# A change to a kernel

A Trainium2 kernel in raw Bass. Each change is traced through the code before it is run; then its result is given, and at the end why.

## The inputs

From the reference program:

~~~python
kernel_name = 'mk_xattn_ffn_d2_seqx_r8_354c93'
~~~

The reference program's inputs, by name, type and shape:

~~~text
x: float32 [8, 256, 128]
ctx_1024: float32 [8, 512, 128]
mask_Bx1x1xS2_ff0: float32 [8, 1, 1, 512]
L0_xattn_wq: float32 [128, 128]
L0_xattn_bq: float32 [128]
L0_xattn_wk: float32 [128, 128]
L0_xattn_bk: float32 [128]
L0_xattn_wv: float32 [128, 128]
L0_xattn_bv: float32 [128]
L0_xattn_wo: float32 [128, 128]
L0_xattn_bo: float32 [128]
L0_ffn_gate_w: float32 [32, 128]
L0_ffn_gate_bias: float32 [32]
L0_ffn_expert_gate: float32 [32, 64, 128]
L0_ffn_expert_up: float32 [32, 64, 128]
L0_ffn_expert_down: float32 [32, 128, 64]
L0_ffn_shared_gate: float32 [128, 128]
L0_ffn_shared_up: float32 [128, 128]
L0_ffn_shared_down: float32 [128, 128]
L1_xattn_Wq: float32 [128, 128]
L1_xattn_bq: float32 [128]
L1_xattn_Wk: float32 [128, 128]
L1_xattn_bk: float32 [128]
L1_xattn_Wv: float32 [128, 128]
L1_xattn_bv: float32 [128]
L1_xattn_Wo: float32 [128, 128]
L1_xattn_bo: float32 [128]
L1_ffn_router_DE: float32 [128, 8]
L1_ffn_w1_eDF: float32 [8, 128, 352]
L1_ffn_w3_eDF: float32 [8, 128, 352]
L1_ffn_w2_eFD: float32 [8, 352, 128]
L1_ffn_ws1_DF: float32 [128, 352]
L1_ffn_ws3_DF: float32 [128, 352]
L1_ffn_ws2_FD: float32 [352, 128]
~~~

## The kernel

This version passes the check below. Parts that the changes do not touch are left out, as marked.

~~~python
import math
from contextlib import ExitStack
import concourse.bass as bass
from concourse import mybir
FP32 = mybir.dt.float32
F32R = mybir.dt.float32r
BF16 = mybir.dt.bfloat16
I32 = mybir.dt.int32
ALU = mybir.AluOpType
ACT = mybir.ActivationFunctionType
AX = mybir.AxisListType
P = 128
B, SQ, SK, D, H = 8, 256, 512, 128, 16
LAYERS = 2
HD = D // H
PAIRS = H // 2
T = B * SQ
TT = T // P
QT = SQ // P
KC = SK // P
STEPS = PAIRS * QT
EPS = 1e-5
SCALE = 1.0 / math.sqrt(HD)
TERMS = [(0, 0), (0, 1), (0, 2), (1, 0), (1, 1), (2, 0)]
RUNS = [(0, 0, 3), (1, 3, 2), (2, 5, 1)]
HALF = 64
# ... lines 27 to 29 left out
VC = HD + 1
# ... lines 31 to 41 left out
for _name, _width in (("groups_before", GROUPS * GROUPS), ("precedence", E1), ("full_tiles", TT),
                      ("experts_before", E1 * E1), ("tile", TILES), ("token", TT)):
# ... lines 44 to 52 stand in the diff
        self.engine, self.passed = engine, {}
    def wait_ge(self, sem, value):
        if value > self.passed.get(sem.name, 0):
            self.engine.wait_ge(sem, value)
            self.passed[sem.name] = value
def k_dmas(n):
    return 16 * sum(4 if m < B else 2 for m in range(n % 3, n + 1, 3))
def q_dmas(n):
# ... lines 61 to 73 stand in the diff
    blk, place = m // UNITS, m % UNITS
# ... lines 75 to 77 left out
def build(nc, A, out):
    stack = ExitStack()
    with stack:
        def sem(name):
            return stack.enter_context(nc.semaphore(name))
        def sbuf(name, shape, dt, scope=stack):
            return scope.enter_context(nc.sbuf_tensor(name, shape, dt))
# ... lines 85 to 93 left out
        wnat = sbuf("wnat", [P, 5, D], FP32)
# ... lines 95 to 113 left out
        down1 = sbuf("down1", [P, E1 + 1, 3, D], FP32)
# ... lines 115 to 124 stand in the diff
        xqT = sbuf("xqT", [P, 2, SQ], F32R, scope)
        kparts = sbuf("kparts", [P, 3, 2, SK], BF16, scope)
        qparts = sbuf("qparts", [P, 3, SQ], BF16, scope)
        vaug = sbuf("vaug", [P, 3 * KC, H * VC + 23], FP32, scope)
# ... lines 129 to 134 left out
        negmax = sbuf("negmax", [P, 2, H, QT], FP32, scope)
# ... lines 136 to 140 left out
        sel0 = sbuf("sel0", [96, EP, P], BF16, ffn0)
# ... lines 142 to 147 left out
        prob = sbuf("prob", [P, 2, 4, KC, SQ], FP32, scope)
# ... lines 149 to 166 left out
        gx = sbuf("gx", [P, TT, D + 1], FP32, ffn1)
# ... lines 168 to 175 stand in the diff
        q_terms = nc.dram_tensor("q_terms", (len(TERMS), P, SQ), BF16, kind="Internal").ap()
# ... lines 177 to 183 stand in the diff
        ld_m = [sem(f"ld_m{i}") for i in range(2)]
        ld_ffn, ld_sel, ld_empty = sem("ld_ffn"), sem("ld_sel"), sem("ld_empty")
# ... lines 186 to 193 left out
        ctx_hi, ctx_lo = sem("ctx_hi"), sem("ctx_lo")
        k_projected, k_roped, k_turned = sem("k_projected"), sem("k_roped"), sem("k_turned")
        k_hi, k_rest, k_rest1, k_mid, k_lo = sem("k_hi"), sem("k_rest"), sem("k_rest1"), sem("k_mid"), sem("k_lo")
        v_projected, v_set = sem("v_projected"), sem("v_set")
# ... lines 198 to 202 left out
        t_done, exp_done, pv_done, o_copied = sem("t_done"), sem("exp_done"), sem("pv_done"), sem("o_copied")
        o_turned, rsum_set, o_normed, o_norm_turned = sem("o_turned"), sem("rsum_set"), sem("o_normed"), sem("o_norm_turned")
# ... lines 205 to 227 left out
        def tensor_program():
# ... lines 229 to 233 left out
            def k_project(n):
                layer = n // B
                pe.wait_ge(aw_lo, layer + 1)
                pe.wait_ge(ctx_lo, n + 1)
                bank_free(M)
                three_products(bank[M], (aw[:, 1, 0, :], aw[:, 1, 1, :]), (ctxT[:, 0, :], ctxT[:, 1, :])).then_inc(k_projected, 1)
                left[M] = (k_roped, 2 * (n - B) + 1) if layer else (k_rest, n + 1)
            def k_project_rotated(n):
# ... lines 242 to 256 stand in the diff
# ... lines 257 to 274 left out
            def stacks_in(n):
                pe.wait_ge(ld_k[n % 3], k_dmas(n))
                pe.wait_ge(ld_q[n % 3], q_dmas(n))
                if n == 0:
                    pe.wait_ge(ld_ones, 192)
            def head_scores(to, n, step, r):
# ... lines 281 to 287 stand in the diff
# ... lines 288 to 295 left out
            def max_turn(n, half, m=M):
# ... lines 297 to 303 left out
# ... lines 304 to 310 stand in the diff
                for k in range(2):
                    for r in range(2):
                        rows = slice(HALF * r, HALF * r + STACK)
                        e = nc.tensor.matmul(bank[m + r][:, k * SQ:(k + 1) * SQ], kstack[n % 3][rows, g, (c + k) * P:(c + k + 1) * P],
# ... lines 315 to 345 stand in the diff
                for qt in range(QT):
                    e = nc.tensor.transpose(bank[m][:, qt * P:(qt + 1) * P], o_norm[:, qt, :], ident[:, :])
                e.then_inc(o_norm_turned, 1)
                left[m] = o_normT_copied, n + 1
# ... lines 350 to 357 left out
            def y_turn(n, m=M):
# ... lines 359 to 366 left out
                left[m] = xT_lo, n + 1
# ... lines 368 to 397 stand in the diff
                        if step == 6:
                            weights_turn(0, FREE)
# ... lines 400 to 411 stand in the diff
                for i in range(BT):
                    t = BT * blk + i
                    pe.wait_ge(xT_lo, t // QT + 1)
                    tok = slice(t * P, (t + 1) * P)
# ... lines 416 to 444 left out
            def ffn_0():
                for m in range(NB * UNITS):
# ... lines 447 to 467 left out
                    if m > 0:
# ... lines 469 to 478 stand in the diff
# ... lines 479 to 500 left out
                    if m == 39:
# ... lines 502 to 507 stand in the diff
# ... lines 508 to 571 left out
            def routed_down(j):
# ... lines 573 to 581 left out
                left[m] = rows_copied, i + 1
# ... lines 583 to 589 stand in the diff
                o_norm_turn(n)
# ... lines 591 to 639 left out
            x_turn(0, FREE)
# ... lines 641 to 653 stand in the diff
            nc.scalar.dma_start(ident[:, :], A["c_ident"]).then_inc(ld_ident, 16)
# ... lines 655 to 662 left out
            def split_weights(layer):
                kinds = 4 if layer else 2
                act.wait_ge(w_scaled, layer + 1)
                if layer:
# ... lines 667 to 675 stand in the diff
                if n < B:
                    act.wait_ge(k_projected, k_products(n))
                    nc.scalar.activation(hi, bank[M], ACT.Identity, bias=col[:, 1:2]).then_inc(k_hi, 1)
# ... lines 679 to 681 left out
            def split_k_rest(n):
                if n < B:
                    act.wait_ge(k_rest, n + 1)
                else:
                    act.wait_ge(k_rest1, n - B + 1)
                nc.scalar.activation(kparts[:, 1, n % 2, :], work[:, n // B, :], ACT.Copy).then_inc(k_mid, 1)
            def split_x(n, m=M):
                act.wait_ge(x_turned, n + 1)
                act.wait_ge(q_projected, n)
                nc.scalar.activation(xqT[:, 0, :], bank[m][:, 0:SQ], ACT.Copy).then_inc(xq_hi, 1)
# ... lines 692 to 699 left out
            def split_q_rest(n):
                if n < B:
                    act.wait_ge(q_rest, n + 1)
                else:
                    act.wait_ge(q_rest1, n - B + 1)
                nc.scalar.activation(qparts[:, 1, :], work[:, 2, SQ:2 * SQ], ACT.Copy).then_inc(q_mid, 1)
            def copy_max(n, half, m=M):
                act.wait_ge(max_turned, 2 * n + half + 1)
                act.wait_ge(ld_m[half], 32 * n)
                nc.scalar.activation(mT[:, half, :], bank[m].bitcast(BF16)[0:24, 0:SQ], ACT.Copy).then_inc(mT_copied, 1)
# ... lines 710 to 720 stand in the diff
# ... lines 721 to 723 left out
            def split_y(n, m=M):
                act.wait_ge(y_turned, n + 1)
                if n >= B:
                    act.wait_ge(u_done, NB * UNITS)
                cols = slice((n % B) * SQ, (n % B + 1) * SQ)
                nc.scalar.activation(xT[:, 0, cols], bank[m][:, 0:SQ], ACT.Copy).then_inc(xT_hi, 1)
# ... lines 730 to 753 stand in the diff
                        if step == 6:
                            copy_weights(0, FREE)
# ... lines 756 to 770 stand in the diff
# ... lines 771 to 784 left out
            def copy_sum_0(blk):
                act.wait_ge(d_done, UNITS * (blk + 1))
# ... lines 787 to 793 stand in the diff
# ... lines 794 to 805 left out
# ... lines 806 to 813 stand in the diff
                        split_y(B - 1, SIDE)
# ... lines 815 to 832 left out
                    if m == 37:
                        split_k(B + 1)
# ... lines 835 to 840 stand in the diff
# ... lines 841 to 870 left out
            def ffn_1():
# ... lines 872 to 874 left out
                act.wait_ge(t_done, STEPS * n)
# ... lines 876 to 884 stand in the diff
# ... lines 885 to 917 left out
            split_k(0)
# ... lines 919 to 924 stand in the diff
# ... lines 925 to 928 left out
        def vector_program():
# ... lines 930 to 963 left out
            def rest_of_k(n):
                ve.wait_ge(w_scaled, 1)
                ve.wait_ge(k_hi, n + 1)
                ve.wait_ge(k_lo, n)
                nc.vector.scalar_tensor_tensor(work[:, 0, :], bank[M], col[:, 1:2], kparts[:, 0, n % 2, :], ALU.add, ALU.subtract).then_inc(k_rest, 1)
# ... lines 969 to 976 left out
            def set_v(n):
# ... lines 978 to 984 stand in the diff
                    bv[:, :].rearrange("p (h v) -> p h v", v=HD).unsqueeze(1).to_broadcast([P, KC, H, HD]), ALU.add).then_inc(v_set, 1)
            def rest_of_x(n, m=M):
                ve.wait_ge(xq_hi, n + 1)
                nc.vector.tensor_tensor(xqT[:, 1, :], bank[m][:, 0:SQ], xqT[:, 0, :].bitcast(FP32), ALU.subtract).then_inc(xq_lo, 1)
            def rest_of_q(n, m=M):
                ve.wait_ge(q_hi, n + 1)
                ve.wait_ge(q_lo, n)
                nc.vector.scalar_tensor_tensor(work[:, 2, SQ:2 * SQ], bank[m][:, 0:SQ], col[:, 0:1], qparts[:, 0, :], ALU.add, ALU.subtract).then_inc(q_rest, 1)
            def rope_q(n):
                ve.wait_ge(q_projected, n + 1)
                ve.wait_ge(q_lo, n)
                for which in range(2):
                    e = nc.vector.scalar_tensor_tensor(work[:, 2, which * SQ:(which + 1) * SQ], bank[M][:, which * SQ:(which + 1) * SQ],
                                                       col[:, 2 * which:2 * which + 1], rope[:, which, 0:SQ], ALU.add, ALU.mult)
                e.then_inc(q_roped, 1)
            def maximum(n, step):
# ... lines 1001 to 1007 stand in the diff
# ... lines 1008 to 1034 left out
            def rest_of_y(n, m=M):
                cols = slice((n % B) * SQ, (n % B + 1) * SQ)
                ve.wait_ge(xT_hi, n + 1)
                nc.vector.tensor_tensor(xT[:, 1, cols], bank[m][:, 0:SQ], xT[:, 0, cols].bitcast(FP32), ALU.subtract).then_inc(xT_lo, 1)
# ... lines 1039 to 1066 stand in the diff
                        for part in {0: (0, 1), 1: (2, 3), 2: (4,), 3: (5, 6), 4: (7, 8), 5: (9,)}.get(step, ()):
# ... lines 1068 to 1073 stand in the diff
            count = {"routed": 0, "planned": 0}
# ... lines 1075 to 1148 left out
            def add_sum_0(blk):
                xs = x[:, BT * blk:BT * blk + BT, :].rearrange("p t d -> p (t d)")
# ... lines 1151 to 1157 stand in the diff
                    if m < EP:
# ... lines 1159 to 1170 left out
                    if m == 38:
# ... lines 1172 to 1177 stand in the diff
                    nc.vector.tensor_tensor(hid0[:, m % 3, :], bank[2 + m % 2], silu0[:, m % 2, :], ALU.mult).then_inc(u_mul, 1)
                    if u < EP:
                        ve.wait_ge(u_mul, m + 1)
                        ve.wait_ge(wb_done, weighted(m + 1))
# ... lines 1182 to 1189 stand in the diff
                        add_output(B - 1, SIDE)
# ... lines 1191 to 1310 left out
            def ffn_1():
                n = LAYERS * B - 1
                ve.wait_ge(t_done, STEPS * n)
# ... lines 1314 to 1322 stand in the diff
# ... lines 1323 to 1355 left out
# ... lines 1356 to 1366 stand in the diff
# ... lines 1367 to 1369 left out
        def pool_program():
            pool = Engine(nc.gpsimd)
            def x_scale(n):
                ts = slice(n % B * QT, n % B * QT + QT)
                pool.wait_ge(exponent_set, 1)
                pool.wait_ge(x_moments, QT * (n + 1))
                nc.gpsimd.tensor_scalar(rstd[:, 0, ts], mv[:, ts, 1], EPS, None, ALU.add).then_inc(x_rstd, 1)
                pool.wait_ge(x_rstd, 2 * n + 1)
                nc.gpsimd.tensor_tensor(rstd[:, 2, ts], rstd[:, 0, ts], rstd[:, 1, ts], ALU.pow).then_inc(x_rstd, 1)
# ... lines 1379 to 1383 left out
            def normalise_x(n):
                pool.wait_ge(x_rstd, 2 * (n + 1))
                pool.wait_ge(x_turned, n)
                normalise(n, 0, x_normed)
            def bias_x(n):
# ... lines 1389 to 1394 left out
# ... lines 1395 to 1401 stand in the diff
            def rest_of_k(n):
                pool.wait_ge(k_hi, n + 1)
                nc.gpsimd.tensor_tensor(work[:, 1, :], work[:, 0, :], kparts[:, 0, n % 2, :], ALU.subtract).then_inc(k_rest1, 1)
            def low_of_k(n):
                pool.wait_ge(k_mid, n + 1)
                nc.gpsimd.tensor_tensor(kparts[:, 2, n % 2, :], work[:, n // B, :], kparts[:, 1, n % 2, :], ALU.subtract).then_inc(k_lo, 1)
            def sum_q(n):
                pool.wait_ge(q_roped, n - B + 1)
                nc.gpsimd.tensor_tensor(work[:, 2, 0:SQ], work[:, 2, 0:SQ], work[:, 2, SQ:2 * SQ], ALU.add).then_inc(q_turned, 1)
            def rest_of_q(n):
                pool.wait_ge(q_hi, n + 1)
                nc.gpsimd.tensor_tensor(work[:, 2, SQ:2 * SQ], work[:, 2, 0:SQ], qparts[:, 0, :], ALU.subtract).then_inc(q_rest1, 1)
            def low_of_q(n):
                pool.wait_ge(q_mid, n + 1)
                nc.gpsimd.tensor_tensor(qparts[:, 2, :], work[:, 2, SQ:2 * SQ], qparts[:, 1, :], ALU.subtract).then_inc(q_lo, 1)
# ... lines 1417 to 1442 left out
            def period(layer, b):
                n = B * layer + b
                for step in range(STEPS):
                    if b >= 0 and step == 0:
                        split_max(n, 1)
# ... lines 1448 to 1470 stand in the diff
                        normalise_y(n - 1)
            def ffn_0():
                for m in range(NB * UNITS):
# ... lines 1474 to 1508 left out
                    if m == 42:
                        rest_of_q(B + 1)
# ... lines 1511 to 1516 stand in the diff
# ... lines 1517 to 1531 left out
# ... lines 1532 to 1537 stand in the diff
# ... lines 1538 to 1540 left out
        def sync_program():
            sp = Engine(nc.sync)
            def load_weights(layer):
# ... lines 1544 to 1550 stand in the diff
                if layer:
                    nc.sync.dma_start(rope[:, :, :], A["c_rope"]).then_inc(ld_w, 16)
                else:
# ... lines 1554 to 1562 stand in the diff
                    sp.wait_ge(ld_k[(n - 2) % 3], k_dmas(n - 2))
# ... lines 1564 to 1566 left out
            def stack_k(n):
# ... lines 1568 to 1571 left out
                if n == B:
                    sp.wait_ge(ld_zero, 96)
                sp.wait_ge(t_done, STEPS * (n - 2))
# ... lines 1575 to 1581 stand in the diff
            def write_q(n):
                sp.wait_ge(q_lo, n + 1)
# ... lines 1584 to 1588 left out
            def stack_q(n):
                i = n % 3
                sp.wait_ge(t_done, STEPS * (n - 2))
# ... lines 1592 to 1598 stand in the diff
# ... lines 1599 to 1606 left out
            def load_ffn_1():
# ... lines 1608 to 1613 left out
                nc.sync.dma_start(rows_in, A["c_rows"]).then_inc(ld_empty, 16)
            def period(layer, b):
# ... lines 1616 to 1630 stand in the diff
            load_weights(0)
            nc.sync.dma_start(x[:, QT:, :], A["x"][:, QT:, :]).then_inc(ld_x, 16)
# ... lines 1633 to 1637 left out
            stack_k(0)
            stack_q(0)
            for b in range(-1, B):
                period(0, b)
            sp.wait_ge(pv_done, 8 * B)
            nc.sync.dma_start(sel0[:, :, :], A["c_sel0"].bitcast(BF16)).then_inc(ld_sel, 16)
            sp.wait_ge(x_added, B)
            load_weights(1)
            sp.wait_ge(zero_row, 1)
# ... lines 1647 to 1680 left out
def constants():
# ... lines 1682 to 1693 left out
    before = np.stack([np.arange(P)[:, None] < np.arange(P)[None, :], np.ones((P, P), bool)], 1) * np.uint16(0x3F80)
    sel0 = np.zeros((96, EP, P), np.uint16)
# ... lines 1696 to 1698 left out
    half = np.arange(0, HD, 2, dtype=np.float32) / np.float32(HD)
    inv = (np.float32(1.0) / np.power(np.float32(10000.0), half)).astype(np.float32)
# ... lines 1701 to 1707 stand in the diff
    return {"c_ones": np.full((STACK - MASK_ROW, H * SQ), 0x3F80, np.uint16), "c_ident": ident, "c_order": order, "c_sel0": sel0, "c_before": before, "c_rows": rows, "c_rope": rope}
def laid_out(a):
    import numpy as np
    a = {k: np.asarray(v) for k, v in a.items()}
# ... lines 1712 to 1718 stand in the diff
    for layer, names in ((0, ["wq", "wk", "wv", "wo"]), (1, ["Wq", "Wk", "Wv", "Wo"])):
# ... lines 1720 to 1751 left out
~~~

## The check

Each version is built for the chip and then run in the instruction-level simulator with its race detector on. The run must end, and the outputs must be finite and agree with the reference within bounds. A version can fail by a data race, a semaphore race, a deadlock, NaN or inf, wrong values, a read of memory that it has not written, or a refusal by the build. The simulator fills memory that was never written with NaN and refuses most reads of bytes that still belong to an earlier tile.

## Change 1, to the kernel above

~~~diff
--- before.py
+++ after.py
@@ -44,9 +44,9 @@
     COLUMNS[_name] = slice(ORDER, ORDER + _width)
     ORDER += _width
 BIG = 1e30
-RING, O, M = 3, 6, 7
+TPAIR, O, M = 2, 6, 7
 WEIGHT, SIDE, SUM = 4, 5, 6
-FREE = 4
+FREE = 0
 SHARED_EARLY = 5
 class Engine:
     def __init__(self, engine):
@@ -61,13 +61,8 @@
     return 16 * 2 * len(range(n % 3, n + 1, 3))
 def k_products(n, which=0):
     return n + 1 if n < B else B + 2 * (n - B) + 1 + which
-def ring_of(n, step, transposed):
-    b = (n if transposed else n - 1) % B
-    if transposed and b == B - 1:
-        return step % 2
-    if n == 0 and not transposed:
-        return step % RING
-    return (STEPS + 2 * STEPS * b + 2 * step + transposed) % RING
+def t_pair(n, step):
+    return 1 if n % B == B - 1 and step % 2 else TPAIR
 def scored_before(n):
     return STEPS * (n if n <= B else n - 1)
 def unit_of(m):
@@ -115,10 +110,10 @@
         gscope = ExitStack()
         gu1 = sbuf("gu1", [P, E1 + 1, 2, 2, F1], F32R, gscope)
         gscope.close()
-        ctx_nat = sbuf("ctx_nat", [P, SK], FP32)
+        ctx_nat = sbuf("ctx_nat", [P, 2, SK], FP32)
         kstack = [sbuf(f"kstack{i}", [P, PAIRS, SK], BF16) for i in range(3)]
         qstack = [sbuf(f"qstack{i}", [P, PAIRS, SQ], BF16) for i in range(3)]
-        spare = sbuf("spare", [P, 3, PAIRS * SQ // 2], FP32)
+        spare = sbuf("spare", [P, 5, SK], FP32)
         scope = ExitStack()
         aw = sbuf("aw", [P, 4, 2, D], F32R, scope)
         ctxT = sbuf("ctxT", [P, 2, SK], F32R, scope)
@@ -168,8 +163,8 @@
         rows = sbuf("rows", [P, TILES, D + 1], FP32, ffn1)
         gxT = sbuf("gxT", [P, 2, 2, 4 * P], F32R, ffn1)
         ffn1.close()
-        ring = [stack.enter_context(nc.psum_tensor(f"ring{i}", [P, 2, 512], FP32)) for i in range(RING)]
-        bank = [ring[i // 2][:, i % 2, :] for i in range(2 * RING)]
+        pair = [stack.enter_context(nc.psum_tensor(f"pair{i}", [P, 2, 512], FP32)) for i in range(3)]
+        bank = [pair[i // 2][:, i % 2, :] for i in range(6)]
         bank += [stack.enter_context(nc.psum_tensor(name, [P, 512], FP32))[:, :] for name in ("outs", "misc")]
         k_terms = nc.dram_tensor("k_terms", (2, len(TERMS), P, SK), BF16, kind="Internal").ap()
         mask_terms = nc.dram_tensor("mask_terms", (B, 3, SK), BF16, kind="Internal").ap()
@@ -177,7 +172,8 @@
         rows_in = nc.dram_tensor("rows_in", (TILES * P, D + 1), FP32, kind="Internal").ap()
         rows_out = nc.dram_tensor("rows_out", (T + TILES * P, D), FP32, kind="Internal").ap()
         ld_x0, ld_x, ld_ident, ld_order = sem("ld_x0"), sem("ld_x"), sem("ld_ident"), sem("ld_order")
-        ld_qkv, ld_w, ld_ctx, ld_ones, ld_zero = sem("ld_qkv"), sem("ld_w"), sem("ld_ctx"), sem("ld_ones"), sem("ld_zero")
+        ld_qkv, ld_w, ld_ones, ld_zero = sem("ld_qkv"), sem("ld_w"), sem("ld_ones"), sem("ld_zero")
+        ld_ctx = [sem(f"ld_ctx{i}") for i in range(2)]
         ld_k = [sem(f"ld_k{i}") for i in range(3)]
         ld_q = [sem(f"ld_q{i}") for i in range(3)]
         k_out, q_out = [sem(f"k_out{i}") for i in range(2)], sem("q_out")
@@ -242,15 +238,16 @@
                 bank_free(M)
                 three_products(bank[M], (aw[:, 3, 0, :], aw[:, 3, 1, :]), (ctxT[:, 0, :], ctxT[:, 1, :])).then_inc(k_projected, 1)
                 left[M] = k_roped, 2 * (n - B) + 2
-            def v_project(n):
-                pe.wait_ge(ld_ctx, 16 * (n + 1))
+            def v_project(n, half=None):
+                pe.wait_ge(ld_ctx[n % 2], 16 * (n // 2 + 1))
                 pe.wait_ge(ld_qkv, 32 * (n // B + 1))
                 bank_free(M)
-                for c in range(KC):
+                for c in range(KC) if half is None else range(2 * half, 2 * half + 2):
                     tok = slice(c * P, (c + 1) * P)
-                    e = nc.tensor.matmul(bank[M][:, tok], ctx_nat[:, tok], wnat[:, 4, :], start=True, stop=True)
-                e.then_inc(v_projected, 1)
-                left[M] = v_set, n + 1
+                    e = nc.tensor.matmul(bank[M][:, tok], ctx_nat[:, n % 2, tok], wnat[:, 4, :], start=True, stop=True)
+                if half != 0:
+                    e.then_inc(v_projected, 1)
+                    left[M] = v_set, n + 1
             def x_turn(n, m=M):
                 pe.wait_ge(ld_ident, 16)
                 if n % B == 0:
@@ -281,7 +278,7 @@
                 g, qt, rows = step // QT, step % QT, slice(HALF * r, HALF * r + (MAX_ROW if n < B else MASK_ROW))
                 return nc.tensor.matmul(to, qstack[n % 3][rows, g, qt * P:(qt + 1) * P], kstack[n % 3][rows, g, :], start=True, stop=True)
             def score(n, step):
-                m = 2 * ring_of(n, step, False)
+                m = 2 * (step % 2)
                 stacks_in(n)
                 bank_free(m)
                 bank_free(m + 1)
@@ -304,7 +301,7 @@
                 left[m] = mT_copied, 2 * n + half + 1
             def score_transposed(n, step):
                 quad, g, c = step // 4, 2 * (step // 4) + step % 2, step % 4 // 2 * 2
-                m = 2 * ring_of(n, step, True)
+                m = 2 * t_pair(n, step)
                 pe.wait_ge(ld_m[quad // 2], 32 * (n + 1))
                 bank_free(m)
                 bank_free(m + 1)
@@ -315,31 +312,31 @@
                                              qstack[n % 3][rows, g, :], start=True, stop=True)
                 e.then_inc(t_done, 1)
                 left[m] = left[m + 1] = exp_done, STEPS * n + step + 1
-            def values(n, quad, half):
-                pe.wait_ge(exp_done, STEPS * n + 4 * quad + 2 * half + 2)
+            def values(n, quad, c):
+                pe.wait_ge(exp_done, STEPS * n + 4 * quad + 2 * (c // 2) + 2)
                 pe.wait_ge(v_set, n + 1)
-                if half == 0 and quad % 2 == 0:
+                if c == 0 and quad % 2 == 0:
                     bank_free(O)
-                for c in (2 * half, 2 * half + 1):
-                    for j in range(4):
-                        h = 4 * quad + j
-                        e = nc.tensor.matmul(bank[O][32 * j:32 * j + 32, (quad % 2) * SQ:(quad % 2 + 1) * SQ],
-                                             vaug[:, KC * (n % 3) + c, h * VC:h * VC + 32], prob[:, quad % 2, j, c, :],
-                                             start=c == 0, stop=c == KC - 1)
+                for j in range(4):
+                    h = 4 * quad + j
+                    e = nc.tensor.matmul(bank[O][32 * j:32 * j + 32, (quad % 2) * SQ:(quad % 2 + 1) * SQ],
+                                         vaug[:, KC * (n % 3) + c, h * VC:h * VC + 32], prob[:, quad % 2, j, c, :],
+                                         start=c == 0, stop=c == KC - 1)
                 e.then_inc(pv_done, 1)
                 left[O] = o_copied, 2 * n + quad // 2 + 1
-            def o_turn(n, m=M):
+            def o_turn(n, qts=range(QT), m=M):
                 pe.wait_ge(o_copied, 2 * n + 2)
                 bank_free(m)
                 used = ident[:, :].rearrange("p (j v) -> p j v", v=32)[:, :, 0:VC]
-                for qt in range(QT):
+                for qt in qts:
                     for k in range(4):
                         at = 4 * VC * (4 * qt + k)
                         e = nc.tensor.matmul(bank[m][:, at:at + 4 * VC].rearrange("p (j v) -> p j v", v=VC),
                                              oT[:, n % 2, k // 2, (k % 2) * SQ + qt * P:(k % 2) * SQ + (qt + 1) * P], used,
                                              start=True, stop=True)
-                e.then_inc(o_turned, 1)
-                left[m] = o_normed, n + 1
+                if QT - 1 in qts:
+                    e.then_inc(o_turned, 1)
+                    left[m] = o_normed, n + 1
             def o_norm_turn(n, m=M):
                 pe.wait_ge(o_normed, n + 1)
                 bank_free(m)
@@ -368,30 +365,33 @@
             def period(layer, b):
                 n = B * layer + b
                 for step in range(STEPS):
+                    if b >= 0:
+                        score_transposed(n, step)
                     if b + 1 < B:
                         score(n + 1, step)
-                    if b >= 2 and step == 0:
-                        y_turn(n - 2)
-                    if b >= 0 and step == 2:
+                    if b + 2 < B:
+                        if step == 0:
+                            q_project(n + 2)
+                        if step == 2:
+                            k_project(n + 2)
+                        if step == 3 and layer:
+                            k_project_rotated(n + 2)
+                        if step in (5, 6):
+                            v_project(n + 2, step - 5)
+                    if b >= 0 and step == 4:
                         max_turn(n, 1)
-                    if b + 2 < B and step == 3:
-                        k_project(n + 2)
-                    if b + 2 < B and step == 4 and layer:
-                        k_project_rotated(n + 2)
-                    if b + 2 < B and step == 5:
-                        x_turn(n + 2)
-                    if b + 2 < B and step == 7:
-                        q_project(n + 2)
-                    if b + 2 < B and step == 9:
-                        v_project(n + 2)
+                    if b >= 1 and step in (7, 8):
+                        o_turn(n - 1, (step - 7,))
                     if b >= 1 and step == 10:
-                        o_turn(n - 1)
+                        o_norm_turn(n - 1)
                     if b >= 1 and step == 11:
-                        o_norm_turn(n - 1)
-                    if b >= 1 and step == 12:
                         o_project(n - 1)
-                    if b + 1 < B and step == 13:
+                    if b + 1 < B and step == 12:
                         max_turn(n + 1, 0)
+                    if b + 3 < B and step == 13:
+                        x_turn(n + 3)
+                    if b >= 1 and step == 15:
+                        y_turn(n - 1)
                     if b == B - 1 and layer == 0:
                         if step == 0:
                             logits(0, FREE)
@@ -400,12 +400,10 @@
                             logits(1, FREE)
                         if step == 13:
                             weights_turn(1, FREE)
-                    if b >= 1 and step == 1:
-                        values(n - 1, 3, 1)
-                    if b >= 0 and step % 2 and step >= 3:
-                        values(n, (step - 3) // 4, (step - 3) % 4 // 2)
-                    if b >= 0:
-                        score_transposed(n, step)
+                    if b >= 1 and step < 3:
+                        values(n - 1, 3, step + 1)
+                    if b >= 0 and step >= 3:
+                        values(n, (step - 3) // 4, (step - 3) % 4)
             def logits(blk, m):
                 pe.wait_ge(rt_lo, 1)
                 bank_free(m)
@@ -469,10 +467,8 @@
                         down_0(m - 1)
                     if place == 2 and blk > 0:
                         finish_0(blk - 1)
-                    if m == 0:
-                        y_turn(B - 2, SIDE)
                     if m == 1:
-                        o_turn(B - 1, SIDE)
+                        o_turn(B - 1, m=SIDE)
                     if m == 3:
                         o_norm_turn(B - 1, SIDE)
                     if m == 4:
@@ -502,6 +498,8 @@
                         x_turn(B + 1)
                     if m == 41:
                         q_project(B + 1)
+                    if m == 47:
+                        x_turn(B + 2)
                     if 35 <= m < 51:
                         score_first(m - 35, 0)
                         score_first(m - 35, 1)
@@ -583,7 +581,6 @@
             def ffn_1():
                 n = LAYERS * B - 1
                 shared_unit(0)
-                y_turn(n - 1)
                 shared_unit(1)
                 o_turn(n)
                 shared_unit(2)
@@ -641,13 +638,16 @@
             k_project(0)
             q_project(0, FREE)
             v_project(0)
+            x_turn(1, FREE)
             for b in range(-1, B):
                 period(0, b)
-            values(B - 1, 3, 1)
+            for c in range(1, KC):
+                values(B - 1, 3, c)
             ffn_0()
             for b in range(B):
                 period(1, b)
-            values(LAYERS * B - 1, 3, 1)
+            for c in range(1, KC):
+                values(LAYERS * B - 1, 3, c)
             ffn_1()
         def scalar_program():
             act = Engine(nc.scalar)
@@ -667,9 +667,9 @@
                     act.wait_ge(q_projected, B)
                 nc.scalar.activation(aw[:, 0:kinds, 0, :], wnat[:, 0:kinds, :], ACT.Copy).then_inc(aw_hi, 1)
             def split_context(n):
-                act.wait_ge(ld_ctx, 16 * (n + 1))
+                act.wait_ge(ld_ctx[n % 2], 16 * (n // 2 + 1))
                 act.wait_ge(k_projected, k_products(n - 1, 1) if n > 0 else 0)
-                nc.scalar.activation(ctxT[:, 0, :], ctx_nat[:, :], ACT.Copy).then_inc(ctx_hi, 1)
+                nc.scalar.activation(ctxT[:, 0, :], ctx_nat[:, n % 2, :], ACT.Copy).then_inc(ctx_hi, 1)
             def split_k(n):
                 hi = kparts[:, 0, n % 2, :]
                 act.wait_ge(k_out[n % 2], 48 * (n // 2))
@@ -710,11 +710,11 @@
             def exponential(n, step):
                 quad, g, c = step // 4, step % 2, step % 4 // 2 * 2
                 act.wait_ge(t_done, STEPS * n + step + 1)
-                act.wait_ge(pv_done, 2 * (4 * n + quad - 1))
+                act.wait_ge(pv_done, KC * (4 * n + quad - 1))
                 nc.scalar.activation(prob[:, quad % 2, 2 * g:2 * g + 2, c:c + 2, :].rearrange("p j c q -> p j (c q)"),
-                                     ring[ring_of(n, step, True)][:, :, :], ACT.Exp).then_inc(exp_done, 1)
+                                     pair[t_pair(n, step)][:, :, :], ACT.Exp).then_inc(exp_done, 1)
             def copy_o(n, half):
-                act.wait_ge(pv_done, 8 * n + 4 * (half + 1))
+                act.wait_ge(pv_done, 16 * n + 8 * (half + 1))
                 act.wait_ge(o_turned, n - 1)
                 nc.scalar.activation(oT[:, n % 2, half, :], bank[O], ACT.Copy).then_inc(o_copied, 1)
             def copy_o_norm(n, m=M):
@@ -730,24 +730,33 @@
             def period(layer, b):
                 n = B * layer + b
                 for step in range(STEPS):
-                    if b >= 1 and step == 1:
+                    if b >= 0:
+                        exponential(n, step)
+                    if b + 2 < B:
+                        if step == 0:
+                            split_context(n + 2)
+                        if step == (3 if layer else 0):
+                            split_q(n + 2)
+                        if step == (6 if layer else 1):
+                            split_q_rest(n + 2)
+                        if step == (5 if layer else 2):
+                            split_k(n + 2)
+                        if step == (7 if layer else 3):
+                            split_k_rest(n + 2)
+                    if b >= 1 and step == 2:
                         copy_o(n - 1, 1)
-                    if b >= 2 and step == 0:
-                        split_y(n - 2)
-                    if b >= 0 and step == 2:
+                    if b >= 0 and step == 4:
                         copy_max(n, 1)
-                    if b + 2 < B and step == (6 if layer else 3):
-                        split_k(n + 2)
-                    if b + 2 < B and step == 5:
-                        split_x(n + 2)
-                    if b + 2 < B and step == (9 if layer else 7):
-                        split_q(n + 2)
-                    if b >= 0 and step == 9:
+                    if b >= 0 and step == 10:
                         copy_o(n, 0)
-                    if b >= 1 and step == 11:
+                    if b >= 1 and step == 10:
                         copy_o_norm(n - 1)
-                    if b + 1 < B and step == 13:
+                    if b + 1 < B and step == 12:
                         copy_max(n + 1, 0)
+                    if b + 3 < B and step == 13:
+                        split_x(n + 3)
+                    if b >= 1 and step == 15:
+                        split_y(n - 1)
                     if b == B - 1 and layer == 0:
                         if step == 0:
                             score_experts(0, FREE)
@@ -756,15 +765,6 @@
                             score_experts(1, FREE)
                         if step == 13:
                             copy_weights(1, FREE)
-                    if b >= 0:
-                        exponential(n, step)
-                    if b + 2 < B:
-                        if step == 0:
-                            split_context(n + 2)
-                        if step == (8 if layer else 4):
-                            split_k_rest(n + 2)
-                        if step == (10 if layer else 8):
-                            split_q_rest(n + 2)
                 if layer == 0 and b == B - 2:
                     act.wait_ge(ld_ffn, 64)
                     nc.scalar.activation(rt_w[:, 0, :], rt_nat[:, :], ACT.Copy).then_inc(rt_hi, 1)
@@ -787,7 +787,7 @@
                 act.wait_ge(sum_turned, blk)
                 nc.scalar.activation(yT0[:, 0, :], bank[SUM], ACT.Copy).then_inc(sum_copied, 1)
             def ffn_0():
-                act.wait_ge(pv_done, 8 * B)
+                act.wait_ge(pv_done, 16 * B)
                 split_experts(EP)
                 for m in range(NB * UNITS):
                     blk, place, u = unit_of(m)
@@ -806,8 +806,6 @@
                     act.wait_ge(g_done, m + 1)
                     act.wait_ge(u_mul, m - 1)
                     nc.scalar.activation(silu0[:, m % 2, :], bank[m % 2], ACT.Silu).then_inc(silu_done, 1)
-                    if m == 0:
-                        split_y(B - 2, SIDE)
                     if m == 3:
                         copy_o_norm(B - 1, SIDE)
                     if m == 8:
@@ -835,6 +833,8 @@
                     if m == 39:
                         split_k_rest(B + 1)
                         split_x(B + 1)
+                    if m == 47:
+                        split_x(B + 2)
                     if m == 46:
                         copy_max(B, 0, SIDE)
                 copy_sum_0(NB - 1)
@@ -876,9 +876,8 @@
                 act.wait_ge(logits_done, NB)
                 nc.scalar.activation(rt_w[:, 0, 0:E1], rt_nat[:, 0:E1], ACT.Copy).then_inc(rt_hi, 1)
                 split_gu(E1)
-                act.wait_ge(pv_done, 8 * LAYERS * B)
+                act.wait_ge(pv_done, 16 * LAYERS * B)
                 shared_silu(0)
-                split_y(n - 1)
                 shared_silu(1)
                 shared_silu(2)
                 copy_o_norm(n)
@@ -919,6 +918,7 @@
             split_k_rest(0)
             split_q(0, FREE)
             split_q_rest(0)
+            split_x(1, FREE)
             for b in range(-1, B):
                 period(0, b)
             copy_o(B - 1, 1)
@@ -978,7 +978,7 @@
                 ve.wait_ge(ones_set, 1)
                 ve.wait_ge(ld_w, 64 * (n // B + 1))
                 ve.wait_ge(v_projected, n + 1)
-                ve.wait_ge(pv_done, 8 * (n - 2))
+                ve.wait_ge(pv_done, 16 * (n - 2))
                 nc.vector.tensor_tensor(
                     vaug[:, KC * (n % 3):KC * (n % 3 + 1), 0:H * VC].rearrange("p c (h v) -> p c h v", v=VC)[:, :, :, 0:HD],
                     bank[M].rearrange("p (c h v) -> p c h v", c=KC, v=HD),
@@ -1001,7 +1001,7 @@
                 g, qt = step // QT, step % QT
                 ve.wait_ge(max_split, 4 * (2 * (n - 2) + g // 4) + 4)
                 ve.wait_ge(s_done, scored_before(n) + step + 1)
-                nc.vector.tensor_reduce(negmax[:, n % 2, 2 * g:2 * g + 2, qt], ring[ring_of(n, step, False)][:, :, :], AX.X, ALU.max,
+                nc.vector.tensor_reduce(negmax[:, n % 2, 2 * g:2 * g + 2, qt], pair[step % 2][:, :, :], AX.X, ALU.max,
                                         negate=True).then_inc(max_done, 1)
             def maximum_first(step, r):
                 h, qt = 2 * (step // QT) + r, step % QT
@@ -1039,28 +1039,29 @@
             def period(layer, b):
                 n = B * layer + b
                 for step in range(STEPS):
-                    if b >= 2 and step == 1:
+                    if b >= 2 and step == 0:
                         rest_of_y(n - 2)
-                    if b + 2 < B and layer == 0 and step == 4:
-                        rest_of_k(n + 2)
-                    if b + 2 < B and layer == 1 and step in (3, 4):
-                        rope_k(n + 2, step - 3)
-                    if b + 2 < B and step == 6:
-                        rest_of_x(n + 2)
-                    if b + 2 < B and layer == 0 and step == 8:
-                        rest_of_q(n + 2)
-                    if b + 2 < B and layer == 1 and step == 7:
-                        rope_q(n + 2)
-                    if b + 2 < B and step == 9:
-                        set_v(n + 2)
-                    if b >= 1 and step == 10:
+                    if b + 2 < B:
+                        if layer == 0 and step == 1:
+                            rest_of_q(n + 2)
+                        if layer == 1 and step == 1:
+                            rope_q(n + 2)
+                        if layer == 0 and step == 3:
+                            rest_of_k(n + 2)
+                        if layer == 1 and step in (3, 4):
+                            rope_k(n + 2, step - 3)
+                        if step == 7:
+                            set_v(n + 2)
+                    if b >= 1 and step == 9:
                         normalise_output(n - 1)
                     if b >= 1 and step == 12:
                         add_output(n - 1)
+                    if b + 3 < B and step == 14:
+                        rest_of_x(n + 3)
                     if b + 1 < B:
                         maximum(n + 1, step)
-                    if b + 2 < B and step == 0:
-                        x_statistics(n + 2)
+                    if b + 3 < B and step == 9:
+                        x_statistics(n + 3)
                     if b >= 1 and step == 12:
                         y_statistics(n - 1)
                     if b == B - 1 and layer == 0:
@@ -1068,6 +1069,8 @@
                             route_tokens(0, part, FREE)
                         for part in {6: (0, 1), 7: (2, 3), 8: (4, 5), 9: (6,), 10: (7,), 11: (8, 9)}.get(step, ()):
                             route_tokens(1, part, FREE)
+                if b == B - 1:
+                    rest_of_y(n - 1)
                 if layer == 0 and b == B - 2:
                     ve.wait_ge(rt_hi, 1)
                     nc.vector.tensor_tensor(rt_w[:, 1, :], rt_nat[:, :], rt_w[:, 0, :].bitcast(FP32), ALU.subtract).then_inc(rt_lo, 1)
@@ -1151,7 +1154,7 @@
                 ve.wait_ge(sum_turned, blk + 1)
                 nc.vector.tensor_tensor(xs, bank[SIDE], xs, ALU.add).then_inc(sum_added, 1)
             def ffn_0():
-                ve.wait_ge(pv_done, 8 * B)
+                ve.wait_ge(pv_done, 16 * B)
                 rest_of_experts(EP)
                 for m in range(NB * UNITS):
                     blk, place, u = unit_of(m)
@@ -1172,6 +1175,10 @@
                         set_v(B + 1)
                     if m == 40:
                         rest_of_x(B + 1)
+                    if m == 43:
+                        x_statistics(B + 2)
+                    if m == 48:
+                        rest_of_x(B + 2)
                     ve.wait_ge(u_done, m + 1)
                     ve.wait_ge(silu_done, m + 1)
                     ve.wait_ge(d_done, m - 2)
@@ -1182,8 +1189,6 @@
                         nc.vector.tensor_tensor(hid0[:, m % 3, :], bank[WEIGHT], hid0[:, m % 3, :], ALU.mult).then_inc(w_mul, 1)
                     if place == 2 and blk > 0:
                         add_sum_0(blk - 1)
-                    if m == 1:
-                        rest_of_y(B - 2, SIDE)
                     if m == 2:
                         normalise_output(B - 1, SIDE)
                     if m == 5:
@@ -1314,9 +1319,8 @@
                 ve.wait_ge(rt_hi, 2)
                 nc.vector.tensor_tensor(rt_w[:, 1, 0:E1], rt_nat[:, 0:E1], rt_w[:, 0, 0:E1].bitcast(FP32), ALU.subtract).then_inc(rt_lo, 1)
                 rest_of_gu(E1, 0)
-                ve.wait_ge(pv_done, 8 * LAYERS * B)
+                ve.wait_ge(pv_done, 16 * LAYERS * B)
                 shared_mul(0)
-                rest_of_y(n - 1)
                 shared_mul(1)
                 normalise_output(n)
                 shared_mul(2)
@@ -1356,11 +1360,13 @@
             x_statistics(0)
             ve.wait_ge(x_rstd, 2)
             normalise(0, 0, x_normed_first)
+            x_statistics(1)
             mask_parts()
             rest_of_x(0, FREE)
             rest_of_k(0)
             set_v(0)
             rest_of_q(0, FREE)
+            rest_of_x(1, FREE)
             for b in range(-1, B):
                 period(0, b)
             ffn_0()
@@ -1395,7 +1401,7 @@
                 nc.gpsimd.tensor_tensor(xs, xs, bo[:, :].unsqueeze(1).to_broadcast([P, QT, D]), ALU.add).then_inc(x_biased, 1)
             def rest_of_context(n):
                 pool.wait_ge(ctx_hi, n + 1)
-                nc.gpsimd.tensor_tensor(ctxT[:, 1, :], ctx_nat[:, :], ctxT[:, 0, :].bitcast(FP32), ALU.subtract).then_inc(ctx_lo, 1)
+                nc.gpsimd.tensor_tensor(ctxT[:, 1, :], ctx_nat[:, n % 2, :], ctxT[:, 0, :].bitcast(FP32), ALU.subtract).then_inc(ctx_lo, 1)
             def sum_k(n):
                 pool.wait_ge(k_roped, 2 * (n - B) + 2)
                 nc.gpsimd.tensor_tensor(work[:, 0, :], work[:, 0, :], work[:, 1, :], ALU.add).then_inc(k_turned, 1)
@@ -1448,23 +1454,27 @@
                     if b + 2 < B:
                         if step == 0:
                             rest_of_context(n + 2)
-                        if step == 1:
-                            x_scale(n + 2)
-                            normalise_x(n + 2)
-                            bias_x(n + 2)
+                        if layer == 0 and step == 2:
+                            low_of_q(n + 2)
+                        if layer == 0 and step == 4:
+                            low_of_k(n + 2)
+                        if layer == 1 and step == 2:
+                            sum_q(n + 2)
+                        if layer == 1 and step == 4:
+                            rest_of_q(n + 2)
                         if layer == 1 and step == 5:
                             sum_k(n + 2)
+                        if layer == 1 and step == 6:
+                            rest_of_k(n + 2)
                         if layer == 1 and step == 7:
-                            rest_of_k(n + 2)
+                            low_of_q(n + 2)
                         if layer == 1 and step == 8:
-                            sum_q(n + 2)
-                        if step == (9 if layer else 5):
                             low_of_k(n + 2)
-                        if layer == 1 and step == 9:
-                            rest_of_q(n + 2)
-                        if step == (10 if layer else 9):
-                            low_of_q(n + 2)
-                    if b + 1 < B and step == 11:
+                    if b + 3 < B and step == 9:
+                        x_scale(n + 3)
+                        normalise_x(n + 3)
+                        bias_x(n + 3)
+                    if b + 1 < B and step == 10:
                         split_max(n + 1, 0)
                     if b >= 1 and step == 13:
                         y_scale(n - 1)
@@ -1511,6 +1521,10 @@
                     if m == 43:
                         low_of_q(B + 1)
                     if m == 44:
+                        x_scale(B + 2)
+                        normalise_x(B + 2)
+                        bias_x(B + 2)
+                    if m == 45:
                         split_max(B, 0)
             def ffn_1():
                 y_scale(LAYERS * B - 1)
@@ -1532,6 +1546,9 @@
             bias_x(0)
             low_of_k(0)
             low_of_q(0)
+            x_scale(1)
+            normalise_x(1)
+            bias_x(1)
             for b in range(-1, B):
                 period(0, b)
             ffn_0()
@@ -1544,7 +1561,7 @@
                 pre = f"L{layer}_"
                 nc.sync.dma_start(wnat[:, :, :], A[pre + "w"]).then_inc(ld_qkv, 16)
                 nc.sync.dma_start(col[:, :], A[pre + "b"]).then_inc(ld_qkv, 16)
-                nc.sync.dma_start(ctx_nat[:, :], A["ctxT"][:, 0:SK]).then_inc(ld_ctx, 16)
+                nc.sync.dma_start(ctx_nat[:, 0, :], A["ctxT"][:, 0:SK]).then_inc(ld_ctx[0], 16)
                 nc.sync.dma_start(wo[:, :], A[pre + "wo"]).then_inc(ld_w, 16)
                 nc.sync.dma_start(bv[:, :], A[pre + "bv"].partition_broadcast(P)).then_inc(ld_w, 16)
                 nc.sync.dma_start(bo[:, :], A[pre + "bo"].partition_broadcast(P)).then_inc(ld_w, 16)
@@ -1554,9 +1571,9 @@
                     nc.sync.dma_start(mask8[:, 0, :], A["mask"]).then_inc(ld_w, 16)
             def load_context(n):
                 b = n % B
-                sp.wait_ge(v_projected, n)
-                sp.wait_ge(ctx_lo, n)
-                nc.sync.dma_start(ctx_nat[:, :], A["ctxT"][:, b * SK:(b + 1) * SK]).then_inc(ld_ctx, 16)
+                sp.wait_ge(v_projected, n - 1)
+                sp.wait_ge(ctx_lo, n - 1)
+                nc.sync.dma_start(ctx_nat[:, n % 2, :], A["ctxT"][:, b * SK:(b + 1) * SK]).then_inc(ld_ctx[n % 2], 16)
             def write_k(n):
                 sp.wait_ge(k_lo, n + 1)
                 if n >= 2:
@@ -1575,7 +1592,7 @@
                 sp.wait_ge(k_out[n % 2], 48 * (n // 2 + 1))
                 for r in range(2):
                     nc.sync.dma_start(kstack[i][HALF * r:HALF * r + MASK_ROW, :, :],
-                                      k_terms[n % 2, :, HALF * r:HALF * (r + 1), :].rearrange("m (d g) k -> m d (g k)", g=PAIRS)).then_inc(ld_k[i], 16)
+                                      k_terms[n % 2].rearrange("m (d r g) k -> r (m d) (g k)", r=2, g=PAIRS)[r]).then_inc(ld_k[i], 16)
                     if n < B:
                         nc.sync.dma_start(kstack[i][HALF * r + MASK_ROW:HALF * r + MAX_ROW, :, :],
                                           mask_terms[n].unsqueeze(1).to_broadcast([3, PAIRS, SK])).then_inc(ld_k[i], 16)
@@ -1592,7 +1609,7 @@
                 sp.wait_ge(q_out, 48 * (n + 1))
                 for r in range(2):
                     nc.sync.dma_start(qstack[i][HALF * r:HALF * r + MASK_ROW, :, :],
-                                      q_terms[:, HALF * r:HALF * (r + 1), :].rearrange("m (d g) q -> m d (g q)", g=PAIRS)).then_inc(ld_q[i], 16)
+                                      q_terms.rearrange("m (d r g) q -> r (m d) (g q)", r=2, g=PAIRS)[r]).then_inc(ld_q[i], 16)
             def stack_max(n, half):
                 sp.wait_ge(mT_copied, 2 * n + half + 1)
                 sp.wait_ge(t_done, STEPS * (n - 2))
@@ -1616,15 +1633,18 @@
                 n = B * layer + b
                 if b == 0:
                     load_ffn_1() if layer else load_ffn_0()
+                if b >= 0 and b + 2 < B and layer == 0:
+                    write_q(n + 2)
                 if b >= 0:
                     stack_max(n, 1)
                 if b + 2 < B:
+                    if b < 0 or layer:
+                        write_q(n + 2)
                     write_k(n + 2)
-                    stack_k(n + 2)
                     if b + 3 < B:
                         load_context(n + 3)
-                    write_q(n + 2)
                     stack_q(n + 2)
+                    stack_k(n + 2)
                 if b + 1 < B:
                     stack_max(n + 1, 0)
             nc.sync.dma_start(x[:, 0:QT, :], A["x"][:, 0:QT, :]).then_inc(ld_x0, 16)
@@ -1701,7 +1721,7 @@
     angle = (np.arange(SK, dtype=np.float32)[:, None] * inv[None, :]).astype(np.float32)
     rope = np.zeros((P, 2, SK), np.float32)
     for row in range(P):
-        d = row % 64 // PAIRS
+        d = row // H
         a = angle[:, d % (HD // 2)].astype(np.float64)
         rope[row, 0] = np.cos(a)
         rope[row, 1] = np.sin(a) * (-1.0 if d < HD // 2 else 1.0)
@@ -1712,7 +1732,7 @@
     def tiles(v):
         return v.reshape(TT, P, D).transpose(1, 0, 2)
     def stacked(w):
-        return w.reshape(*w.shape[:-1], PAIRS, 2, HD).swapaxes(-3, -2).swapaxes(-2, -1).reshape(w.shape)
+        return np.moveaxis(w.reshape(*w.shape[:-1], PAIRS, 2, HD), -3, -1).swapaxes(-3, -2).reshape(w.shape)
     def half(w):
         return np.roll(w.reshape(*w.shape[:-1], H, HD), HD // 2, axis=-1).reshape(w.shape)
     r = {"x": tiles(a["x"]), "ctxT": a["ctx_1024"].reshape(-1, D).T, "mask": a["mask_Bx1x1xS2_ff0"].reshape(B, SK)}
~~~

### Trace

1. The hunks in order.
- Constants: `RING` gone, `TPAIR=2`, `FREE` 4→0; `t_pair` replaces `ring_of`.
- SBUF: `ctx_nat` gets two halves; `spare` becomes `[P, 5, SK]`.
- PSUM: `ring` renamed `pair`, same six banks.
- `ld_ctx` becomes two semaphores.
- PE: `v_project` and `o_turn` can run in halves; `score` uses pair `step % 2`; `score_transposed` uses `t_pair`; `values` takes one `c`, so `pv_done` rises 16 per batch instead of 8. The period is reordered; x runs one batch further ahead; y_turn moves to step 15.
- ACT, DVE, Pool: same reorder; `pv_done` thresholds rewritten in `exponential`, `copy_o`, `set_v`, `ffn_0`, `ffn_1`.
- SP: context double buffer, stack layout, order inside `period`.
- Host: `stacked` and the rope rows follow the new row order.

2. SBUF size. `ctx_nat` grows from 2048 to 4096 bytes per partition. `spare` was 3·1024·4 = 12288 and is 5·512·4 = 10240. The sum is unchanged, so whatever follows keeps its address. `kstack` and `qstack` move by 2048 under `gu1`. Could `gu1` be written over a live stack? `split_gu(E1)` stands in ACT's `ffn_1`, after its `exponential(15, 15)`, which waits for the last `t_done`; the PE has read the stacks by then.

3. Pairs. Scores use banks 0-3, transposed scores 4-5. With b = 7 no `score` runs, so odd steps may take banks 2-3 and `FREE` bank 0 serves logits. `bank_free` precedes each use, and `exponential` reads `pair[t_pair(n, step)]`, the same pair the PE wrote. Closed.

4. Context. `load_context(n)` waits `v_projected >= n-1` and `ctx_lo >= n-1`, meaning n-2, the last user of half n%2, is finished. Counts: `ld_ctx[0]` gets n = 0, 2, 4, 6 for 64, then `load_weights(1)` makes 80, and `16 * (8 // 2 + 1)` = 80. Agreement.

5. q_project at 0 is freed by DVE `rest_of_q` at 1; k_project at 2 by `rest_of_k` at 3; max_turn at 4 by ACT `copy_max` at 4; v halves at 5 and 6 by `set_v` at 7, which stands before `maximum(n+1, 7)`; o_turn halves at 7 and 8 by `normalise_output` at 9; o_norm_turn at 10 by ACT `copy_o_norm` at 10; o_project at 11 by `add_output` at 12; max_turn at 12 by ACT `copy_max` at 12; x_turn at 13 by `rest_of_x` at 14; y_turn at 15 by `rest_of_y(n-2)` at step 0 of the next period. No consumer stands behind an instruction that needs a later PE step. In layer 1, `rope_q` at 1 and `rope_k` at 3 and 4 also precede their maxima. No cycle.

6. The x pipeline. `x_turn(1, FREE)` runs before the periods, period -1 turns 2, and `q_project(n+2)` at step 0 reads what was split before. `split_x` waits `q_projected >= n`, protecting `xqT`. In layer 1 x_turn(B+2) comes at m = 47, after q_project(B+1) at 41; statistics at 43 and scale at 44 precede it. The y set is complete too: periods turn 0..6, `rest_of_y` covers 0..5 and then 6 after the loop.

7. Counting `pv_done`. `values` now increments once per c: 4 quads × 4 = 16 per batch. `exponential` waits `KC * (4 * n + quad - 1)`: for quad 2, 4(4n+1), quad 0 complete, whose last values run at PE step 6. `copy_o` waits 16n+8 and 16n+16. `set_v` waits 16(n-2). `ffn_0` waits 16·8 = 128. All these fit.

8. Is every waiter on `pv_done` converted? The SP program, after its layer-0 periods, still has
`sp.wait_ge(pv_done, 8 * B)`
`nc.sync.dma_start(sel0[:, :, :], A["c_sel0"].bitcast(BF16)).then_inc(ld_sel, 16)`.
No hunk touches it. 8·B is 64. Formerly 64 was the end of all eight batches; now 64 is reached when batch 3 finishes, 16·4. So the wait no longer covers batches 4 to 7.

9. Does something else hold SP until batch 7 ends? SP's last period, b = 7, does only `stack_max(7, 1)`: `b + 2 < B` and `b + 1 < B` are false and the new `write_q` is guarded. `stack_max(7, 1)` waits `mT_copied >= 16`, which ACT raises in `copy_max(7, 1)` at step 4, and `t_done >= 80`. Both are met around step 4 of batch 7. It must precede `score_transposed(7, 8)`, which waits for its DMA. So SP reaches the `sel0` load while quads 2 and 3 of batch 7 still have to run: their exponentials write `prob`, and values read it until `pv_done` 128.

10. Does `sel0` share bytes with live data? `sel0` is allocated in scope `ffn0`, after `negmax`; `prob` is allocated later, in `scope`, at line 148. The close of `ffn0` between them is in left-out lines. The printed lines support the overlay: the ffn1 tensors follow the same pattern with a printed `ffn1.close()`, and the load's only gate was the end of all values, which read `prob` and `vaug`. With `sel0` at the start of `prob`, its bytes are those of `prob[:, 0, 0, ...]`, rewritten by `exponential(7, 8)` and read by `values(7, 2, c)`.

11. Nothing orders those accesses with the DMA. The Trainium skill (architecture overview) states that the engines run independently and are ordered only through semaphores, and that unsynchronised access to the same memory is a hazard. Here the DMA issue depends only on `mT_copied` and on `pv_done` at 64.

12. Remaining places, briefly. Vaug slot n%3 is covered by 16(n-2). The two q and k rearranges use the same `(d r g)` split as `stacked`, and rope's `d = row // H` matches it with H = 16.

13. Forecast. The stale threshold lets the `sel0` load run into batch 7's use of `prob`, unordered on every schedule; a detector should report it before any wrong value reaches an output. The one reservation is the left-out close of `ffn0`.

Verdict before the run: it fails with a data race (chance of passing: 5 in 100).

### Result

The version failed with a data race.

~~~text
RaceCondition: Single-core race (core 0)
WRITE(sel0) without proper synchronization with prior op WRITE(prob) which is Activation instruction #227, but this WRITE is only synchronized with Activation instructions through #225. The current op is SDMA packets on HWDGE queue of SP (qSPDynamicHW) engines 0,1,2,3,4,5,6,7,8,9,10,11,12,13,14,15 (#149 on engine 0).
Prior Instruction I-7138 : ACT Activation wait:S[t_done]>=119 out=[dt.float32@prob_set+4608:[[8192, 128], [1024, 2], [1, 512]]] in=[dt.float32@pair2_set:[[1024, 128], [1, 1024]], 0, 1, 0] func=ActivationFunctionType.Exp  update:S[exp_done]++1
Current Instruction I-11502 :  SP DMACopy wait:S[pv_done]>=64 out=[dt.bfloat16@sel0_set:[[2048, 96], [1, 2048]]] in=[dt.bfloat16@in_c_sel0_set:[[2048, 96], [1, 2048]]] queue=qSPDynamicHW mode=Copy oob_is_err=True cce_op=AluOpType.bypass single_packet=False ant_dge_precooked=True  update:S[ld_sel]+=16
~~~

## Trying a fix

Step 8 already found this: the message's `wait:S[pv_done]>=64` is the SP gate `8 * B`, reached at batch 3 now that `values` gives 16 per batch. The named `WRITE(prob)`, waiting `t_done` 119, is `exponential(7, 6)`. The gate must be 16·8 = 128, as in `ffn_0`; no other printed threshold keeps the factor 8.

~~~diff
--- before.py
+++ after.py
@@ -1660,5 +1660,5 @@
             for b in range(-1, B):
                 period(0, b)
-            sp.wait_ge(pv_done, 8 * B)
+            sp.wait_ge(pv_done, 16 * B)
             nc.sync.dma_start(sel0[:, :, :], A["c_sel0"].bitcast(BF16)).then_inc(ld_sel, 16)
             sp.wait_ge(x_added, B)
~~~

A `pv_done` of 128 comes after the last `values` of batch 7, each of which waited for its exponentials, so every write and read of `prob` precedes the load. PE, ACT and DVE reach that count without `sel0`, so no cycle arises. The risk is a second fault hidden behind this one: a left-out line with an old `pv_done` count, or an ordering in the reordered layer-1 periods or in the feed-forward part. Chance of passing: 77 in 100.

The patched version passed the check.

The run confirms that 128 closes the reported race and that the check finds no second fault behind it; it ran in the simulator, and the patched version was not run on a chip. The try's "every write and read of `prob`" holds for layer 0 only: layer 1 writes and reads `prob` again after `ffn_0`, and the gate says nothing about that use. The patch cures the fault. SP gives up only the early `sel0` load, which was never safe, and the change keeps its new order. No other printed `pv_done` threshold needs mending. No run tested the change's other hunks alone.

## Why change 1 failed

The deciding rule is from the message, and the Trainium skill's architecture overview agrees: engines are ordered only by semaphores, and unsynchronised access to the same memory is a real hazard. Before the change a batch added 4·2 = 8 to `pv_done`, so the SP line stood for the end of all eight batches and kept the load behind the last use of `prob`. A chip could lose `sel0` data or spoil `prob`; the failing version was not run on one.

The trace in hindsight. Steps 8 and 9 decided it: the unconverted `8 * B`, and SP held only by `stack_max(7, 1)`. Step 10 rested on left-out lines and a false guess, "With `sel0` at the start of `prob`"; the reported write is in quad 1's half of `prob`, by `exponential(7, 6)`, not `exponential(7, 8)`. Step 9's "quads 2 and 3" leaves out the rest of quad 1's exponentials, steps 5 to 7, which follow `copy_max(7, 1)` in ACT's program. Step 11's "depends only on `mT_copied` and on `pv_done` at 64" omits `t_done` 80, which step 9 itself gives. The first result settles the doubt about the left-out `ffn0` lines: the bytes are shared. The pass of the patched version agrees with step 7's converted counts.

To carry over. When a change alters how often or by how much a semaphore is incremented, check every wait on it in every engine's program, including the one that only issues DMAs, and recompute what each unchanged threshold now means.
